# A change to a kernel

A Trainium2 kernel in raw Bass. Each change is traced through the code before it is run; then its result is given, and at the end why.

## The inputs

The reference program's inputs, by name, type and shape:

~~~text
x: float32 [6250, 128]
src: int32 [206250]
dst: int32 [206250]
edge_attr_64: float32 [206250, 64]
edge_weight: float32 [206250]
L0_gnn_Wk: float32 [128, 128]
L0_gnn_bk: float32 [128]
L0_gnn_Wm: float32 [128, 128]
L0_gnn_bm: float32 [128]
L0_gnn_Wq: float32 [128, 128]
L0_gnn_bq: float32 [128]
L0_gnn_W1: float32 [128, 128]
L0_gnn_b1: float32 [128]
L0_gnn_gamma: float32 [128]
L0_gnn_beta: float32 [128]
L0_gnn_W2: float32 [128, 128]
L0_gnn_b2: float32 [128]
L1_gnn_Wq: float32 [128, 128]
L1_gnn_bq: float32 [128]
L1_gnn_Wk: float32 [128, 128]
L1_gnn_bk: float32 [128]
L1_gnn_Wv: float32 [128, 128]
L1_gnn_bv: float32 [128]
L1_gnn_We: float32 [64, 8]
L1_gnn_be: float32 [8]
L1_gnn_Wo: float32 [128, 128]
L1_gnn_bo: float32 [128]
L2_gnn_W: float32 [4, 128, 32]
L2_gnn_a_src: float32 [4, 32, 1]
L2_gnn_a_dst: float32 [4, 32, 1]
L3_gnn_W1: float32 [128, 128]
L3_gnn_b1: float32 [128]
L3_gnn_W2: float32 [128, 128]
L3_gnn_b2: float32 [128]
~~~

## The kernel

This version passes the check below. Parts that the changes do not touch are left out, as marked.

~~~python
from contextlib import ExitStack
import concourse.bass as bass
from concourse import mybir
F32 = mybir.dt.float32
I32 = mybir.dt.int32
I16 = mybir.dt.int16
BF16 = mybir.dt.bfloat16
ALU = mybir.AluOpType
ACT = mybir.ActivationFunctionType
AX = mybir.AxisListType
P = 128
N, D, E = 6250, 128, 206250
# ... lines 13 to 18 left out
T = 1612
EP = P * T
K = 13
IT = T // K
assert EP >= E and T % (2 * K) == 0
PADN = 6271
assert N <= PADN < NPAD
NN = PADN // P + 1
# ... lines 27 to 38 left out
class Seq:
# ... lines 40 to 44 left out
    def value(self, k):
        return self.base + k if self.i is None else self.i * self.per + (self.base + k)
    def wait(self):
        self.eng.wait_ge(self.sem, self.value(self.k))
    def do(self, ins):
        self.did(ins)
        self.wait()
# ... lines 52 to 60 left out
def graph_layers_kernel(nc, A, out):
    with ExitStack() as ctx:
        def sb(name, shape, dt=F32):
            return ctx.enter_context(nc.sbuf_tensor(name, shape, dt))
        sems = {}
        def S(name):
            if name not in sems:
                sems[name] = ctx.enter_context(nc.semaphore(name))
            return sems[name]
# ... lines 70 to 73 left out
        def line(v):
            return Line(v, S("line_steps"), line_total)
        def dram(name, shape, dt=F32):
            return nc.dram_tensor(name, shape, dt).ap()
        psB = ctx.enter_context(nc.psum_tensor("psB", [P, 4, 512], F32))
        psR = ctx.enter_context(nc.psum_tensor("psR", [P, 4, 512], F32))
        psC = psR[:, 0:2, :].rearrange("p a b -> p (a b)")
        psA = psR[:, 2, :]
# ... lines 82 to 86 left out
        ident = sb("ident", [P, P])
        ones = sb("ones", [P, P])
        before = sb("before", [P, P])
        after = sb("after", [P, P])
# ... lines 91 to 100 left out
        bncol = sb("bncol", [P, 8])
        we_wide = sb("we_wide", [P, WE_AT + P])
        be_col = sb("be_col", [P, 1])
        wo_1 = sb("wo_1", [P, D])
        bo_1 = sb("bo_1", [P, D])
        w_2 = sb("w_2", [P, D + 8])
        avec = sb("avec", [P, 2, D])
        w3raw = sb("w3raw", [P, 2, D])
        w3t = sb("w3t", [P, 2, D])
        b3 = sb("b3", [P, 2, D])
        oth_i = [sb(f"oth_i{o}", [P, T + 2 * K], I32) for o in range(2)]
        restart = [sb(f"restart{o}", [P, IT, K + 1], BF16) for o in range(2)]
        ew = sb("ew", [P, T])
        endix = [sb(f"endix{o}", [P, NB], I32) for o in range(2)]
        spos = [sb(f"spos{o}", [P, NB], I32) for o in range(2)]
# ... lines 116 to 121 stand in the diff
        region = sb("region", [P, 2 * K * (WS + D)])
        rows_s = [region[:, b * K * WS:(b + 1) * K * WS].rearrange("p (t w) -> p t w", w=WS) for b in range(2)]
        rows_d = [region[:, 2 * K * WS + b * K * D:2 * K * WS + (b + 1) * K * D].rearrange("p (t w) -> p t w", w=D) for b in range(2)]
        ix_s = [sb(f"ix_s{b}", [P, K], I32) for b in range(2)]
        pay = [sb(f"pay{b}", [P, K, PW]) for b in range(2)]
        s_max = sb("s_max", [P, 8, K + 1])
        m_ext = sb("m_ext", [P, 8, K + 1])
        rst = sb("rst", [P, 8, K + 1])
        dd = sb("dd", [P, 8, K + 1])
        ww = sb("ww", [P, 8, K])
        WORK = 14900
        work = sb("work", [P, WORK])
        at = [0]
        def nb(g):
            return min(BPG, NN - g * BPG)
# ... lines 137 to 147 left out
        psrow = [w_view(K * 144) for _ in range(2)]
# ... lines 149 to 162 left out
        pcol_i = [sb(f"pcol_i{b}", [P, KE], I32) for b in range(2)]
# ... lines 164 to 166 left out
        eid_i = region[:, 2 * C:3 * C].bitcast(I32)
        HT = T // 2
        raw_src = region[:, 0:T].bitcast(I32)
        raw_dst = region[:, 2 * C:2 * C + T].bitcast(I32)
        same = region[:, 0:T]
        cmp_n = region[:, C:2 * C]
        seg_i = region[:, 3 * C:3 * C + T].bitcast(I32)
# ... lines 174 to 179 left out
        nid_i = sb("nid_i", [P, NB], I32)
        part_i = sb("part_i", [P, 8], I32)
        diag2 = sb("diag2", [P, 2, P])
        end_rows = [sb(f"end_rows{o}", [P, 2 * P]) for o in range(2)]
        ends_i = sb("ends_i", [P, 2], I32)
# ... lines 185 to 188 left out
        NB2 = IT // 2
# ... lines 190 to 192 left out
        nt_i = [sb(f"nt_i{o}", [P, NB2 + 1], I32) for o in range(2)]
# ... lines 194 to 211 left out
        next_i = sb("next_i", [P, 1], I32)
        flag_f = sb("flag_f", [P, 2])
        flag_i = sb("flag_i", [P, 1], I32)
# ... lines 215 to 221 left out
        src_rows = [work[:, 0:HT].bitcast(I16), work[:, HT:2 * HT].bitcast(I16), region[:, 2 * C + HT:2 * C + 2 * HT].bitcast(I16),
                    region[:, 3 * C + 2 * T:3 * C + 2 * T + HT].bitcast(I16), tab_flat[:, 0:HT].bitcast(I16)]
        pays = [pay0, hst2[:, :, :].rearrange("p j d -> p (j d)")[:, 0:KP * PW].rearrange("p (t w) -> p t w", w=PW)]
        payT = hst[:, :, :].rearrange("p j d -> p (j d)")[:, 0:PT * P].rearrange("p (k r) -> p k r", r=P)
        psrow_src = [stat[:, :, :, :].rearrange("p j a h -> p (j a h)")[:, b * K * 12:(b + 1) * K * 12] for b in range(2)]
        keys_dram = dram("keys_in", [2, P, C])
        sorted_dram = dram("keys_sorted", [2, P * C])
        pay_dram = dram("payload", [EP, PW])
        paya_dram = dram("payload_by_dst", [EP, PW])
        q0_t = dram("q0", [NN * P, D])
        k0_t = dram("k0", [NN * P, D])
        qm0_t = dram("qm0", [NN * P, 264])
        q1_t = dram("q1", [NN * P, D])
        kv1_t = dram("kv1", [NN * P, 2 * D])
# ... lines 236 to 241 stand in the diff
        edx_t = dram("start_ed2", [EP + NPAD, 4])
        class Pass:
            def __init__(self, name, H, dh, soft, tabs, tabd, near, W):
                self.name, self.H, self.dh, self.soft = name, H, dh, soft
                self.tabs, self.tabd, self.near, self.W = tabs, tabd, near, W
                self.o = 0 if name == "pB" else 1
                self.HF = near.shape[1] if near is not None else D
                self.made = 3 if near is not None else 2
                self.F = H * (dh + 1) if soft else D
                self.ps = dram(f"state_{name}", [EP + 1, W])
            def s(self, what):
# ... lines 253 to 258 stand in the diff
                hold = self.near is not None
                return {"free0": 1 + half, "free1": 1 + half, "prep": 3, "dotted": IT * hold, "steps": self.steps * IT,
                        "near_in0": 16 * half * hold, "near_in1": 16 * half * hold, "made": self.made * IT, "held": IT * hold,
                        "laid": 1 + IT, "carried": 1 + IT, "laid0": half, "laid1": half, "arg": exps, "decay": exps, "scanned": IT,
                        "sent0": 16 + 16 * half, "sent1": 16 + 16 * half, "ends_in0": 16 * nb_like(NG + 1 & ~1), "ends_in1": 16 * nb_like(NG | 1), "ends_ready": NG,
                        "carry_dve": 3 if self.soft else 1, "carry_pe": 3 if self.soft else 1, "carry_act": 4 * self.soft,
                        "head_in": 16 * hold, "prow_in": 16, "patched": 1,
                        "prow_out": 16}[what]
            def base(self, what):
                return sum(q.total(what) for q in passes[:passes.index(self)])
            def on(self, what, value):
                return self.s(what), value + self.base(what)
        PB = Pass("pB", H0, 0, True, k0_t, q0_t, qxb_t, 12)
        PA = Pass("pA", H0, 32, False, qm0_t, k0_t, qxa_t, D)
        P1 = Pass("p1", H1, 16, True, kv1_t, q1_t, qxa_t, 144)
        P2 = Pass("p2", H2, 32, True, h2_t, ed2_t, edx_t, 136)
# ... lines 275 to 280 stand in the diff
            q.maxima_ps = near_ps[:, 0:1024] if q.early else psC
            q.turned_ps = near_ps[:, 1024:2048] if q.early else near_ps[:, 0:1024]
        few = PB.F * (K + 1)
        PB.zt, PB.prod = spare(0, D * (K + 1)), spare(1792, K * D).rearrange("p (t f) -> p t f", f=D)
        PB.bv, PB.abig, PB.st = [spare(8448 + i * few, few) for i in range(3)]
        PB.psrow = psrow_src
        PB.steps, PB.needs = 9, [("spread_out", 16 * NN)]
        PA.steps, PA.needs = 6, [("edges_ready", 1), ("qm_out", 16 * NG), ("spread_out", 32 * NN)]
        P1.steps, P1.needs = 8, [("j1_out0", 32 * (NG + 1 >> 1)), ("j1_out1", 32 * (NG >> 1))]
        P2.steps, P2.needs = 11, [("j2_out0", 32 * (NG + 1 >> 1)), ("j2_out1", 32 * (NG >> 1))]
        P3.steps, P3.needs = 3, [("j3_out", 16 * NG)]
        PB.started = [("spread_out", 16 * NN)]
        PA.started = [("spread_out", 32 * NN)]
        SCATTER = [16 * nb_like(NG + 1 & ~1), 16 * nb_like(NG | 1)]
        P1.started = [(f"scat_out{b}", SCATTER[b]) for b in range(2)]
# ... lines 296 to 301 left out
        def constants_pool(g):
            g.memset(ident[:, :], 0.0).then_inc(S("c_fill"), 1)
# ... lines 304 to 313 left out
            g.affine_select(out=ident[:, :], in_=ident[:, :], compare_op=ALU.not_equal, fill=1.0, base=0,
# ... lines 315 to 334 left out
        def zeros_chunk_sp(sp, i):
            c = 2 * K // 2
            sp.dma_start(qxa_t[0:EP, :].rearrange("(p r) w -> p (r w)", p=P)[:, bass.ds(i * (2 * K * D), 2 * K * D)].rearrange("p (r w) -> p r w", w=2 * D),
                         zero_t[:, 0:2 * D].unsqueeze(1).to_broadcast([P, c, 2 * D])).then_inc(S("zeroed_a"), 16)
        def padding_dve(v):
            nc.vector.memset(X.bitcast(I32), PADN).then_inc(S("padded"), 1)
            nc.vector.memset(Y.bitcast(I32), PADN).then_inc(S("padded"), 1)
            nc.vector.memset(xsb[:, N // P:NB, :], 0.0).then_inc(S("padded"), 1)
            nc.vector.memset(next_i[:, :], PADN).then_inc(S("padded"), 1)
            nc.vector.memset(eps_t[:, :], EPS).then_inc(S("padded"), 1)
            nc.vector.memset(ctz[:, :], 0.0).then_inc(S("dummies"), 1)
            for o in range(2):
                nc.vector.memset(oth_i[o][:, T:T + 2 * K], 0).then_inc(S("dummies"), 1)
# ... lines 348 to 353 left out
            nc.vector.memset(seg_i[PAD_ROW:P, PAD_COL:T], PADN).then_inc(S("dummies"), 1)
            nc.vector.memset(oth_i[1][PAD_ROW:P, PAD_COL:T], PADN).then_inc(S("dummies"), 1)
# ... lines 356 to 365 left out
            q = line(v)
# ... lines 367 to 375 left out
        def loads_sp(sp):
# ... lines 377 to 387 left out
            for name, dst in (("src", X), ("dst", Y)):
                d = dst.bitcast(I32)
# ... lines 390 to 419 left out
            for q in passes:
                sp.dma_start(q.ps[EP:EP + 1, :], ctz[:, 0:q.W]).then_inc(S("dummy_rows"), 16)
            edges_in(sp, (("dst", seg_i), ("src", oth_i[1])), S("edges_in"))
        NLOADS = 6 + 6 + 3 + 3 + 3 + 2 + 1 + 6
        NDUMMY = 5
        def keys_dve(v):
            v.wait_ge(S("ends_in"), 96)
            v.wait_ge(S("consts"), CONSTS)
            q = line(v)
            srcs, dsts = X.bitcast(I32), Y.bitcast(I32)
            kb, ka = keyin[0].bitcast(I32), keyin[1].bitcast(I32)
# ... lines 431 to 450 left out
        def flag_dve(v):
            q = line(v)
# ... lines 453 to 456 left out
        def unsorted(eng):
            eng.wait_ge(S("keys_made"), 3)
            return eng.value_load(flag_i[0:1, 0:1], min_val=0, max_val=1)
# ... lines 460 to 497 left out
        def sort_dve(v, o):
# ... lines 499 to 511 left out
            def flip_signed(to, a, uppers, j):
                (t0, t1), ((lo0, _), (lo1, _)) = pairs_by_sign(to, j), pairs_by_sign(a, j)
                (_, hi0), (_, hi1) = pairs_by_sign(uppers, j)
# ... lines 515 to 571 left out
        def sort_act(act, o, lp):
            for back in range(2):
                turn = 2 * (lp - 1) + back
                for h in range(2):
# ... lines 576 to 580 left out
                    nc.scalar.copy(to, a).then_inc(S("sort_uppers"), 1)
        def sort_pe(pe, o, lp):
            n = sum(range(1, LOGC + 1)) + sum(range(1, lp)) + LOGC * (lp - 1)
            for back in range(2):
# ... lines 585 to 588 left out
                for h in range(2):
                    pe.wait_ge(S("sort_steps"), o * SORT_STEPS + steps[h])
                    for c in range(C // P):
                        if (c // 4 % 2 if back and lp > 1 else c // 8) == h:
                            ins = nc.tensor.transpose(sum_ps[:, c * P:(c + 1) * P], keys[:, c * P:(c + 1) * P], ident[:, :])
# ... lines 594 to 606 left out
        def proj_on(nm, what, value):
            before = "j1 j2 j3".split().index(nm)
            return S("proj_" + what), value + before * (NG + (what in ("tr", "ht")))
        def norm_dve(v, nm, g, q=None):
# ... lines 611 to 620 left out
        def factors_dve(v, nm, g):
            q = line(v)
# ... lines 623 to 639 left out
        def take_dve(v, nm, ncol, g):
            n, b = nb(g), g % 2
            v.wait_ge(*proj_on(nm, "mm", g + 1))
            if g > 1:
                v.wait_ge(S(f"{nm}_out{b}"), 32 * (g // 2))
                v.wait_ge(S(f"scat_out{b}"), SCATTERED.index(nm) * SCATTER[b] + 16 * nb_like(g))
# ... lines 646 to 651 left out
        def proj_turn_pe(pe, nm, g):
            pe.wait_ge(*proj_on(nm, "norm", g + 1))
            pe.wait_ge(*proj_on(nm, "ht", g + 1))
            for j in range(nb(g)):
                ins = nc.tensor.transpose(psA[:, j * P:(j + 1) * P], hst[:, j, :], ident[:, :])
# ... lines 657 to 664 left out
        def proj_act(act, nm, g):
# ... lines 666 to 668 left out
            nc.scalar.copy(hT[:, 1, 0:nb(g) * P], psA[:, 0:nb(g) * P]).then_inc(S("proj_ht"), 1)
        def proj_sp(sp, nm, tabs):
            for g in range(NG):
                sp.wait_ge(*proj_on(nm, "norm" if nm == "j3" else "tab", g + 1))
                for t, a, z in tabs:
                    src = blocks(h3_all, g) if nm == "j3" else tabs2[g % 2][:, 0:nb(g), a:z]
                    sp.dma_start(rows_of(t, g), src).then_inc(S("j3_out" if nm == "j3" else f"{nm}_out{g % 2}"), 16)
        def beside_sort_dve(v):
            flag_dve(v)
            q = line(v)
# ... lines 679 to 705 left out
        def proj0_sort_act(act):
# ... lines 707 to 710 left out
            for g in range(NG):
# ... lines 712 to 714 left out
                nc.scalar.copy(hT[:, 0, :], psB[:, 3, :]).then_inc(S("ht0"), 1)
# ... lines 716 to 726 left out
                nc.scalar.copy(near_qk[:, :, g * BPG:g * BPG + n, :], psB[:, 0:2, 0:n * D].rearrange("p k (j d) -> p k j d", d=D))
                nc.scalar.copy(tab_m[g % 2][:, 0:n, :], psB[:, 2, 0:n * D].rearrange("p (j d) -> p j d", d=D)).then_inc(S("tab0"), 1)
            for lp in range(len(BEFORE_GROUP) + 1, LOGP + 1):
                sort_act(act, 0, lp)
        def proj0_sort_pe(pe):
            pe.wait_ge(S("act_made"), 2 * NB + 5)
            for g in range(NG):
# ... lines 734 to 736 left out
                for j in range(BPG):
                    ins = nc.tensor.transpose(psB[:, 3, j * P:(j + 1) * P], hst[:, j, :], ident[:, :])
# ... lines 739 to 764 left out
        def scatter_pool(g_, nm, a, z, t):
            for g in range(NG):
                g_.wait_ge(*proj_on(nm, "tab", g + 1))
                for j in range(nb(g)):
                    k = g * BPG + j
                    g_.indirect_dma_start(t, bass.IndirectOffsetOnAxis(ap=spos[1][:, k:k + 1], axis=0), tabs2[g % 2][:, j, a:z], None)\
# ... lines 771 to 780 left out
        def dst_act(act, again):
# ... lines 782 to 786 left out
            def do(ins):
                did(ins)
                act.wait_ge(S("dst_steps"), steps[0])
# ... lines 790 to 794 left out
            did(nc.scalar.copy(seg16[1].bitcast(I16), seg_i))
            did(nc.scalar.copy(segf[1], seg_i))
            do(nc.scalar.copy(head_i[1][:, :], seg_i[:, 0:1]))
# ... lines 798 to 800 left out
            did(nc.scalar.mul(diag2[:, 0, :], ident[:, :], segf[1][:, 0:1]))
            do(nc.scalar.mul(diag2[:, 1, :], ident[:, :], segf[1][:, T - 1:T]))
            act.wait_ge(S("dst_rows"), again + 1)
            do(nc.scalar.copy(end_rows[1][:, :], psB[:, 0, 0:2 * P]))
# ... lines 805 to 810 left out
            did(nc.scalar.copy(nt_i[1][:, 0:NN], nt_q[1][:, 0:NN]))
# ... lines 812 to 817 left out
        def dst_pool(g_, again):
# ... lines 819 to 821 left out
            for j in range(NN):
                if j >= 4:
                    g_.wait_ge(S("nt_counted"), again * NN + j - 3)
                g_.indirect_dma_start(dst_rows[j % 4], None, keyrow_t[1], bass.IndirectOffsetOnAxis(ap=nt_i[1][:, j:j + 1], axis=0))\
# ... lines 826 to 833 left out
        def again_sp(sp):
            sp.wait_ge(S("nt_counted"), NN)
            sp.dma_start(raw_dst, sorted_dram[1, 0:EP].bitcast(I32).rearrange("(p t) -> p t", t=T)).then_inc(S("raw_in"), 16)
            sp.wait_ge(S("raw_in"), 16)
        def again_dve(v):
# ... lines 839 to 843 left out
            q.do(nc.vector.tensor_scalar(oth_i[1][:, 0:T], raw_dst, 0x3FFFF, 0, ALU.bitwise_and, ALU.bitwise_or))
# ... lines 845 to 855 left out
        def src_sp(sp):
            sp.dma_start(raw_src, sorted_dram[0, 0:EP].bitcast(I32).rearrange("(p t) -> p t", t=T)).then_inc(S("raw_in"), 16)
            sp.wait_ge(S("tables_made"), 2)
            sp.dma_start(keyrow_t[0], seg16[0].bitcast(I16)).then_inc(S("keyrow_out"), 16)
        def src_pe(pe):
            pe.wait_ge(S("tables_made"), 1)
            nc.tensor.matmul(psC[:, 0:2 * P], ones[:, :], diag2[:, :, :].rearrange("p a b -> p (a b)"), start=True, stop=True).then_inc(S("ends_rows"), 1)
            for g in range(NG):
# ... lines 864 to 867 left out
                if g == DST_AT:
                    pe.wait_ge(S("nt_cum"), g + 2)
                    nc.tensor.matmul(psA[:, 0:NN], down1[:, :], nt_c[1][:, 1:NN + 1], start=True, stop=False)
                    nc.tensor.matmul(psA[:, 0:NN], wrap1[:, :], nt_c[1][:, 0:NN], start=False, stop=True).then_inc(S("nt_prev"), 1)
# ... lines 872 to 878 left out
        def src_pool(g_):
# ... lines 880 to 882 left out
            for g in range(NG + ROWS_LEAD):
                if g < NG:
                    for j in range(g * BPG, g * BPG + nb(g)):
# ... lines 886 to 890 left out
                        g_.indirect_dma_start(src_rows[j % 5], None, keyrow_t[0], bass.IndirectOffsetOnAxis(ap=nt_i[0][:, j:j + 1], axis=0))\
# ... lines 892 to 894 left out
                if g >= ROWS_LEAD:
                    k = g - ROWS_LEAD
                    g_.wait_ge(S("nodes_ready"), k + 1)
                    for j in range(k * BPG, k * BPG + nb(k)):
                        g_.indirect_dma_start(qxb_t, bass.IndirectOffsetOnAxis(ap=spos[0][:, j:j + 1], axis=0), near_qk[:, 0, j, :], None).then_inc(S("spread_out"), 16)
        def spread_dst_pool(g_):
            g_.wait_ge(S("zeroed_a"), 16 * (IT // 2))
            for j in range(NN):
                g_.indirect_dma_start(qxa_t, bass.IndirectOffsetOnAxis(ap=spos[1][:, j:j + 1], axis=0), near_qk[:, 1, j, :], None).then_inc(S("spread_out"), 16)
# ... lines 904 to 919 left out
        def src_dve(v):
            q = line(v)
# ... lines 922 to 931 left out
            for h in range(2):
                q.did(nc.vector.tensor_scalar(diag2[:, h, :], ident[:, :], ends_f[:, h:h + 1], None, ALU.mult))
# ... lines 934 to 950 left out
            def rest_of_keys():
                q.did(nc.vector.tensor_copy(head_i[0][:, :], seg_i[:, 0:1]))
                q.did(nc.vector.tensor_scalar(oth_i[0][:, 0:T], raw_src, 0x1FFF, 0, ALU.bitwise_and, ALU.bitwise_or))
# ... lines 954 to 956 left out
            def dst_begins():
                v.wait_ge(S("nt_prev"), DST_AT + 2)
                begins_dve(v, q, 1, 0, NN, psA[:, 0:NN])
# ... lines 960 to 971 left out
        def masks_dve(v, q, o):
            seg, first, last = segf[o], end_rows[o][:, 0:P], end_rows[o][:, P:2 * P]
# ... lines 974 to 978 left out
            q.did(nc.vector.scalar_tensor_tensor(out=contT[o][:, :], in0=first, scalar=seg[:, T - 1:T], in1=after[:, :],
                                                 op0=ALU.is_equal, op1=ALU.mult))
            q.do(nc.vector.scalar_tensor_tensor(out=bias2[o][:, :], in0=last, scalar=seg[:, 0:1], in1=before[:, :],
# ... lines 982 to 985 left out
        def payload_in(sp, c):
# ... lines 987 to 996 left out
            for j, (a, z, k) in enumerate(parts):
# ... lines 998 to 1001 left out
                sp.dma_start(attrs[b][a:z, 0:k, :], A["edge_attr_64"][bass.ds(r, n), :].rearrange("(p t) w -> p t w", t=k)).then_inc(done, 16)
                sp.dma_start(pcol_i[b][a:z, 0:k], A["src"][bass.ds(r, n)].rearrange("(p t) -> p t", t=k)).then_inc(done, 16)
                sp.dma_start(pcol_f[b][a:z, 0:k], A["edge_weight"][bass.ds(r, n)].rearrange("(p t) -> p t", t=k)).then_inc(done, 16)
        def payload_out(sp, c):
            sp.wait_ge(S("pay_made"), c + 1)
            for t in (pay_dram, paya_dram):
                sp.dma_start(t[bass.ds(c * (P * KE), P * KE), :].rearrange("(p t) w -> p (t w)", t=KE), pays[c % 2][:, 0:KE, :].rearrange("p t w -> p (t w)")).then_inc(S(f"pay_out{c % 2}"), 16)
        PAY_AT = KE // 2 * P
        pay_ps = sum_ps[:, PAY_AT:PAY_AT + PT * P].rearrange("p (k r) -> p k r", r=P)
        def payload_pe(pe):
            def back(c):
                pe.wait_ge(S("pay_copied"), 2 * c + 2)
                for k in range(PT):
                    ins = nc.tensor.transpose(pay_ps[:, k, :], payT[:, k, :], ident[:, :])
                ins.then_inc(S("pay_mm"), 1)
            pe.wait_ge(*PB.on("prep", 3))
            for c in range(NPAY):
# ... lines 1019 to 1021 left out
                for u in range(KE // 2):
                    ins = nc.tensor.transpose(sum_ps[:, u * P:(u + 1) * P],
                                              attrs[c % 2][:, 2 * u:2 * u + 2, :].rearrange("p a w -> p (a w)"), ident[:, :])
# ... lines 1025 to 1037 left out
        def payload_act(act, c):
            if c < NPAY:
                act.wait_ge(S("attr_tr"), c + 1)
            if c:
                act.wait_ge(S("pay_mm"), 2 * c)
                nc.scalar.copy(pays[(c - 1) % 2][:, :, 2:10].rearrange("p (k t) w -> p k t w", k=PT),
# ... lines 1044 to 1048 left out
            nc.scalar.copy(attrT[:, :, :].rearrange("p a b -> p (a b)"), sum_ps[:, 0:PAY_AT])\
# ... lines 1050 to 1052 left out
            nc.scalar.copy(pays[b][:, 0:KE, 0:1].rearrange("p t w -> p (t w)"), pcol_i[b][:, :]).then_inc(S("pay_cols"), 1)
            nc.scalar.copy(pays[b][:, 0:KE, 1:2].rearrange("p t w -> p (t w)"), pcol_f[b][:, :]).then_inc(S("pay_cols"), 1)
            act.wait_ge(S("pay_cols"), c * 2 + 2)
            act.sem_inc(S("attr_free"), 1)
        def paysort_pool(g_):
            for b in range(2):
                g_.wait_ge(S(f"pay_out{b}"), 16 * NPAY)
            with g_.Fori(0, IT // 2) as i:
                for b in range(2):
# ... lines 1062 to 1064 left out
                    g_.tensor_copy(ix_s[b][:, :], oth_i[1][:, bass.ds(i * (2 * K) + b * K, K)]).then_inc(S(f"paya_ix{b}"), 1)
                    g_.wait_ge(S(f"paya_ix{b}"), i + 1)
                    g_.sem_inc(S("pool_go"), 1)
                    for k in range(K):
                        g_.indirect_dma_start(pay[b][:, k, :], None, pay_dram, bass.IndirectOffsetOnAxis(ap=ix_s[b][:, k:k + 1], axis=0))\
                          .then_inc(S(f"paya_in{b}"), 16)
        def paysort_dve(v):
            for b in range(2):
                v.sem_inc(S(f"paya_cols{b}"), 1)
            with v.Fori(0, IT // 2) as i:
                for b in range(2):
                    v.wait_ge(S(f"paya_in{b}"), i * (16 * K) + 16 * K)
                    cols = bass.ds(i * (2 * K) + b * K, K)
                    nc.vector.tensor_copy(oth_i[1][:, cols], pay[b][:, :, 0]).then_inc(S(f"paya_cols{b}"), 1)
                    nc.vector.tensor_copy(ew[:, cols], pay[b][:, :, 1]).then_inc(S(f"paya_cols{b}"), 1)
            for b in range(2):
                v.wait_ge(S(f"paya_cols{b}"), IT + 1)
        def weights_sp(sp):
            sp.wait_ge(S("ew_padded"), 1)
            edges_in(sp, (("edge_weight", ew),), S("ew_in"))
        def paysort_sp(sp):
            for b in range(2):
                sp.sem_inc(S(f"paya_out{b}"), 16)
            with sp.Fori(0, IT // 2) as i:
                for b in range(2):
                    sp.wait_ge(S(f"paya_in{b}"), i * (16 * K) + 16 * K)
                    sp.dma_start(paya_dram.rearrange("(p t) w -> p t w", t=T)[:, bass.ds(i * (2 * K) + b * K, K), :],
                                 pay[b][:, :, :]).then_inc(S(f"paya_out{b}"), 16)
            for b in range(2):
                sp.wait_ge(S(f"paya_out{b}"), 16 * (IT // 2) + 16)
        def pass_pool(g_, q):
            wd_s = q.tabs.shape[1]
            for nm in q.needs:
# ... lines 1098 to 1112 stand in the diff
            return a[:, 0:f * (K + 1)].rearrange("p (f t) -> p f t", t=K + 1)
        def head_rows(q, at=0):
            base = near_ps[:, D * (K + 1):] if q is PB else sum_ps[:, HEADS_AT:]
            return base[:, at:at + q.H * (K + 1)].rearrange("p (h t) -> p h t", t=K + 1)
        def weights_at(q, b):
            if q is P3:
                return near_ps[:, b * 512:b * 512 + K]
            return sum_ps[:, HEADS_AT:HEADS_AT + q.H * K].rearrange("p (h t) -> p h t", t=K)
        def decay_at(q, b):
            return q.abig if q is PB or q is P3 and b else q.bv
        def terms(q):
            return f_by_t(q.bv if q is PB else sum_ps, q.F)
        def pass_dve(v, q):
            H, dh, F, HF = q.H, q.dh, q.F, q.HF
            f2 = lambda a: a.rearrange("p h t -> p (h t)")
# ... lines 1128 to 1139 left out
            for b in range(2):
                nc.vector.tensor_copy(ix_s[b][:, :], oth_i[q.o][:, b * K:(b + 1) * K]).then_inc(q.s(f"free{b}"), 1)
# ... lines 1142 to 1144 left out
                nc.vector.tensor_tensor_scan(near_ps[:, 0:m], near_ps[:, 0:m], q.zt[:, 0:m], 0.0, ALU.mult, ALU.add).then_inc(q.s("held"), 1)
            def half(i, b, last):
                c = Seq(v, q.s("steps"), q.base("steps") + b * q.steps, i, 2 * q.steps)
                t0 = i * (2 * K) + b * K
                cols = bass.ds(t0, K)
                rs, rd = rows_s[b], rows_d[b]
                n = i * 2 + b
                s = head_rows(q)[:, :, 1:K + 1]
                def carried():
                    v.wait_ge(*q.on("carried", n + 1))
                def leave():
                    if q is P1:
                        c.wait()
                        v.sem_inc(q.s(f"free{b}"), 1)
                        return
# ... lines 1160 to 1166 stand in the diff
                    nc.vector.tensor_tensor(q.prod, rs[:, :, 0:D], hv[:, :, 1:K + 1].rearrange("p f t -> p t f"), ALU.mult).then_inc(q.s("dotted"), 1)
                    v.wait_ge(*q.on("dotted", n + 1))
                    if q is not PB:
                        carried()
                    c.did(nc.vector.tensor_reduce(s.rearrange("p h t -> p t h"), q.prod.rearrange("p t (h d) -> p t h d", h=H), AX.X, ALU.add))
                if q is PB:
                    leave()
                if q is PA:
                    c.wait()
                    c.did(nc.vector.tensor_tensor(heads(ww, q), s, rs[:, :, 2 * D:2 * D + H].rearrange("p t h -> p h t"), ALU.subtract))
                if q is P1:
                    v.wait_ge(S(f"bias_in{b}"), i * 16 + 16)
                    c.wait()
                    c.do(nc.vector.scalar_tensor_tensor(out=s, in0=s, scalar=float(dh) ** -0.5, in1=pay[b][:, :, 2:2 + H].rearrange("p t h -> p h t"),
# ... lines 1181 to 1188 left out
                if q.soft:
# ... lines 1190 to 1195 left out
                    if q is P1:
                        v.wait_ge(q.own("restarts"), n + 2)
                    else:
                        c.did(nc.vector.tensor_copy(rsh[:, :, 1:K + 1], restart[q.o][:, bass.ds(n, 1), 1:K + 1].to_broadcast([P, H, K])))
# ... lines 1200 to 1206 left out
                if q.soft or q is PA:
                    c.wait()
                    v.sem_inc(q.s("arg"), 1)
                    if not last:
                        hold_rows(n + 1)
                    elif q.early:
                        maxima_dve(v, q, line(v))
# ... lines 1214 to 1217 left out
                if q is P3:
# ... lines 1219 to 1239 left out
            for i in range(IT // 2 - 1):
                for b in range(2):
                    half(i, b, False)
            for b in range(2):
                half(IT // 2 - 1, b, b == 1)
        def near_rows_act(act, q, i, b):
# ... lines 1246 to 1249 left out
            nc.scalar.copy(f_by_t(q.zt, q.HF)[:, :, 1:K + 1].rearrange("p f t -> p t f"), rows_d[b][:, :, :].rearrange("p t w -> p (t w)")[:, 0:K * q.HF].rearrange("p (t f) -> p t f", f=q.HF))\
              .then_inc(q.s("made"), 1)
        def near_start_act(act, q, i, b):
            n = i * 2 + b
            if isinstance(i, int) and i == 0 and b == 0:
                act.wait_ge(*q.on("head_in", 16))
                nc.scalar.copy(f_by_t(q.zt, q.HF)[:, :, 0:1], head[:, 0:q.HF].unsqueeze(2)).then_inc(q.s("made"), 1)
            else:
                act.wait_ge(*q.on("dotted", n))
                nc.scalar.copy(f_by_t(q.zt, q.HF)[:, :, 0:1], f_by_t(near_ps, q.HF)[:, :, K:K + 1]).then_inc(q.s("made"), 1)
            act.wait_ge(*q.on("made", n * 3 + 2))
            nc.scalar.activation(f_by_t(near_ps, q.HF), restart[q.o][:, bass.ds(n, 1), :].to_broadcast([P, q.HF, K + 1]), ACT.Exp).then_inc(q.s("made"), 1)
        def plain_decay_act(act, q, i, b):
            n = i * 2 + b
            return nc.scalar.activation(f_by_t(decay_at(q, b), q.F), restart[q.o][:, bass.ds(n, 1), :].to_broadcast([P, q.F, K + 1]), ACT.Exp)
        def restarts_act(act, q, n):
            nc.scalar.copy(heads(rst, q)[:, :, 1:K + 1], restart[q.o][:, bass.ds(n, 1), 1:K + 1].to_broadcast([P, q.H, K])).then_inc(q.own("restarts"), 1)
        def next_rows_act(act, q, i, b):
            nc.scalar.copy(ix_s[b][:, :], oth_i[q.o][:, bass.ds(i * (2 * K) + b * K + 2 * K, K)]).then_inc(q.own(f"next{b}"), 1)
        def weighted_act(act, q, i, b):
            nc.scalar.copy(weights_at(q, b), cnt[:, bass.ds(i * (2 * K) + b * K, K)]).then_inc(q.s("made"), 1)
            plain_decay_act(act, q, i, b).then_inc(q.s("made"), 1)
        def pass_act(act, q):
# ... lines 1273 to 1278 left out
            def two(i, last):
                for b in range(2):
                    n = i * 2 + b
                    final = last and b
                    if q.near is not None and q is not PB and not final:
                        near_start_act(act, q, i + b, 1 - b)
                    if q is P1 and not last:
# ... lines 1286 to 1303 left out
                    if q.near is not None and not last:
# ... lines 1305 to 1308 left out
                    act.wait_ge(*q.on(f"sent{b}", i * 16 + 16))
                    pr = q.psrow[b][:, 0:K * W].rearrange("p (t w) -> p t w", w=W)
                    if q is P1:
                        nc.scalar.copy(head_rows(q)[:, :, 0:1], heads(m_ext, q)[:, :, K:K + 1])
                    nc.scalar.copy(bvh.rearrange("p h j t -> p (h j) t")[:, :, 0:1], stv[:, :, K:K + 1]).then_inc(q.s("carried"), 1)
                    ins = nc.scalar.copy(pr[:, :, 0:F], stv[:, :, 1:K + 1].rearrange("p f t -> p t f"))
                    if q.soft:
                        ins = nc.scalar.copy(pr[:, :, F:F + H], heads(m_ext, q)[:, :, 1:K + 1].rearrange("p h t -> p t h"))
                    if q is PB:
                        ins = nc.scalar.copy(pr[:, :, F + H:F + H + 1].rearrange("p t w -> p (t w)"), cnt[:, bass.ds(i * (2 * K) + b * K, K)])
# ... lines 1319 to 1321 left out
            if q is P1:
                for b in range(2):
                    act.sem_inc(q.own(f"next{b}"), 1)
                nc.scalar.copy(head_rows(q)[:, :, 0:1], heads(m_ext, q)[:, :, K:K + 1]).then_inc(q.own("restarts"), 1)
# ... lines 1326 to 1330 left out
            else:
                weighted_act(act, q, 0, 0)
            for i in range(IT // 2 - 1):
                two(i, False)
            two(IT // 2 - 1, True)
            if q is PB:
                payload_act(act, NPAY)
        def pass_store(sp, q, i, b):
            sp.wait_ge(*q.on(f"laid{b}", i + 1))
            sp.dma_start(q.ps[0:EP, :].rearrange("(p t) w -> p (t w)", t=T)[:, bass.ds(i * (2 * K * q.W) + b * K * q.W, K * q.W)],
                         q.psrow[b][:, 0:K * q.W]).then_inc(q.s(f"sent{b}"), 16)
        def bias_load(sp, n, b):
            sp.dma_start(pay[b][:, :, :].rearrange("p t w -> p (t w)"),
                         paya_dram.rearrange("(p t) w -> p (t w)", t=T)[:, bass.ds(n * (2 * K * PW) + b * K * PW, K * PW)])\
              .then_inc(S(f"bias_in{b}"), 16)
# ... lines 1346 to 1351 stand in the diff
            if q.near is not None:
                for nm in q.started:
                    sp.wait_ge(S(nm[0]), nm[1])
            for b in range(2):
                if q.near is not None:
                    near_load(sp, q, 0, b)
                if q is P1:
                    bias_load(sp, 0, b)
            def two(i, last):
                if q is PB:
                    zeros_chunk_sp(sp, i)
                for b in range(2):
                    if not last and q.near is not None:
                        sp.wait_ge(*q.on("made", i * 6 + (3 * b + 1)))
                        near_load(sp, q, i + 1, b)
                    if not last and q is P1:
                        sp.wait_ge(S(f"bias_used{b}"), i + 1)
                        bias_load(sp, i + 1, b)
                    if q is PB and not b and i + 2 < NPAY:
                        payload_in(sp, i + 2)
                    if q is PB and b and i:
                        payload_out(sp, i - 1)
                    pass_store(sp, q, i, b)
                if q is PB and last:
                    payload_out(sp, i)
            if q is PB:
                payload_in(sp, 0)
                payload_in(sp, 1)
            peeled = 2 if q is PB else 1
            for i in range(IT // 2 - peeled):
                two(i, False)
            for i in range(IT // 2 - peeled, IT // 2):
                two(i, i == IT // 2 - 1)
        def maxima_dve(v, q, c):
            dw = q.dwide[:, 0:q.H * P].rearrange("p (h r) -> p h r", h=q.H)
            c.do(nc.vector.tensor_tensor(dw, ident[:, :].unsqueeze(1).to_broadcast([P, q.H, P]),
                                         heads(m_ext, q)[:, :, K:K + 1].to_broadcast([P, q.H, P]), ALU.mult))
            v.sem_inc(q.s("carry_dve"), 1)
        def carry_dve(v, q):
            H, dh, F = q.H, q.dh, q.F
            c = line(v)
            stv = q.st[:, 0:F * (K + 1)].rearrange("p (f t) -> p f t", t=K + 1)
            if not q.early:
                v.wait_ge(*q.on("laid", IT + 1))
# ... lines 1396 to 1435 left out
        def carry_pool(g_, q):
            for b in range(2):
                g_.wait_ge(*q.on(f"sent{b}", 16 * (IT // 2) + 16))
            at = bass.IndirectOffsetOnAxis(ap=patch_i[q.o][:, 0:1], axis=0)
# ... lines 1440 to 1442 left out
        def carry_pe(pe, q):
# ... lines 1444 to 1452 left out
            for h in range(H):
                ins = nc.tensor.transpose(q.turned_ps[:, h * P:(h + 1) * P], q.wwide[:, h * P:(h + 1) * P], ident[:, :])
# ... lines 1455 to 1462 left out
        def carry_act(act, q):
# ... lines 1464 to 1469 left out
            nc.scalar.copy(q.dwide[:, 0:n], q.turned_ps[:, 0:n]).then_inc(q.s("carry_act"), 1)
# ... lines 1471 to 1473 left out
        def ends_pool(g_, q):
            g_.wait_ge(*q.on("prow_out", 16))
            g_.wait_ge(S("dummy_rows"), 16 * NDUMMY)
            for g in range(NG + 1):
                if g < NG:
                    for j in range(g * BPG, g * BPG + nb(g)):
                        g_.indirect_dma_start(ends(q)[:, j, :], None, q.ps, bass.IndirectOffsetOnAxis(ap=endix[q.o][:, j:j + 1], axis=0))\
# ... lines 1481 to 1507 left out
        def bias_dve(v, b, q=None):
            (q or line(v)).do(nc.vector.tensor_tensor(xsb[:, :, :], xsb[:, :, :], b[:, :].unsqueeze(1).to_broadcast([P, NB, D]), ALU.add))
        def end0_dve(v):
            c = line(v)
# ... lines 1512 to 1542 left out
        def end0_pe(pe):
            for g in range(NG):
# ... lines 1545 to 1547 left out
                for j in range(nb(g)):
                    ins = nc.tensor.transpose(psA[:, j * P:(j + 1) * P], ends(PA)[:, g * BPG + j, :], ident[:, :])
# ... lines 1550 to 1568 left out
        def end0_act(act):
            for g in range(NG):
                n = nb(g) * P
                act.wait_ge(S("e0_tr"), g + 1)
                nc.scalar.copy(hT[:, 0, 0:n], psA[:, 0:n]).then_inc(S("e0_at"), 1)
# ... lines 1574 to 1634 left out
        def end1_pe(pe):
            def turn(g):
                pe.wait_ge(S("e1_steps"), g * 3 + 3)
                for j in range(nb(g)):
                    ins = nc.tensor.transpose(psD[:, j * P:(j + 1) * P], vals[:, j, :], ident[:, :])
# ... lines 1640 to 1659 left out
        def end1_act(act):
            def turned(g):
                act.wait_ge(S("end_tr"), g + 2)
                nc.scalar.copy(hT[:, 0, 0:nb(g) * P], psD[:, 0:nb(g) * P]).then_inc(S("end_at"), 1)
# ... lines 1664 to 1670 left out
        def weights3_pe(pe):
            pe.wait_ge(S("loaded"), 16 * NLOADS)
            pe.wait_ge(S("consts"), CONSTS)
            for j in range(2):
                ins = nc.tensor.transpose(psA[:, j * P:(j + 1) * P], w3raw[:, j, :], ident[:, :])
            ins.then_inc(S("pe_made"), 1)
            pe.wait_ge(S("act_made"), 2 * NB + 3)
        def weights3_act(act):
            act.wait_ge(S("pe_made"), 2)
            nc.scalar.copy(w3t[:, :, :].rearrange("p a b -> p (a b)"), psA[:, 0:2 * P]).then_inc(S("act_made"), 1)
        def end3_dve(v):
            q = P3
            q3 = line(v)
# ... lines 1684 to 1709 left out
        def end3_pe(pe):
            for g in range(NG):
                pe.wait_ge(S("e3_factors"), g * 2 + 2)
                for u, t in ((0, hst), (1, tab)):
                    for j in range(nb(g)):
                        ins = nc.tensor.transpose(psB[:, u, j * P:(j + 1) * P], t[:, j, 0:D], ident[:, :])
# ... lines 1716 to 1723 left out
        def end3_act(act):
            for g in range(NG):
                n = nb(g) * P
                act.wait_ge(S("end_tr"), g + (NG + 2))
                nc.scalar.copy(hT[:, :, 0:n], psB[:, 0:2, 0:n]).then_inc(S("end_at"), 1)
        def end3_sp(sp):
            sp.wait_ge(S("j3_out"), 16 * NG)
            sp.wait_ge(*P3.on("laid", IT + 1))
# ... lines 1732 to 1743 left out
        def _(sp):
# ... lines 1745 to 1748 left out
                sort_sp(sp, 1)
                again_sp(sp)
            with sp.If(unsorted(sp) < 1):
                sp.sem_inc(S("keyrow_out"), 16)
                sp.sem_inc(S("raw_in"), 16)
            src_sp(sp)
            pass_sp(sp, PB)
            stats_sp(sp)
            for b in range(2):
                sp.wait_ge(S(f"pay_out{b}"), 16 * NPAY)
            with sp.If(unsorted(sp) > 0):
                paysort_sp(sp)
            pass_sp(sp, PA)
            with sp.If(unsorted(sp) < 1):
# ... lines 1763 to 1772 stand in the diff
            constants_pool(g_)
            dst_pool(g_, 0)
            with g_.If(unsorted(g_) > 0):
                dst_pool(g_, 1)
            src_pool(g_)
            pass_pool(g_, PB)
            spread_dst_pool(g_)
            carry_pool(g_, PB)
            ends_pool(g_, PB)
            with g_.If(unsorted(g_) > 0):
                paysort_pool(g_)
            pass_pool(g_, PA)
            carry_pool(g_, PA)
            ends_pool(g_, PA)
# ... lines 1787 to 1794 left out
            pass_pool(g_, P3)
            carry_pool(g_, P3)
            ends_pool(g_, P3)
        @block.vector
        def _(v):
            padding_dve(v)
            keys_dve(v)
            sort_dve(v, 0)
            with v.If(unsorted(v) > 0):
                sort_dve(v, 1)
                again_dve(v)
            src_dve(v)
            pass_dve(v, PB)
            carry_dve(v, PB)
            stats_dve(v)
            with v.If(unsorted(v) > 0):
                paysort_dve(v)
# ... lines 1812 to 1817 stand in the diff
            pass_dve(v, P1)
            carry_dve(v, P1)
            end1_dve(v)
            pass_dve(v, P2)
            carry_dve(v, P2)
            end2_dve(v)
            with v.If(unsorted(v) < 1):
                v.wait_ge(S("ew_in"), 48)
            pass_dve(v, P3)
            carry_dve(v, P3)
            end3_dve(v)
        @block.scalar
        def _(act):
            norm0_act(act)
            weights3_act(act)
            dst_act(act, 0)
            proj0_sort_act(act)
            with act.If(unsorted(act) > 0):
                for lp in range(1, LOGP + 1):
                    sort_act(act, 1, lp)
                again_act(act)
            with act.If(unsorted(act) < 1):
                no_again_act(act)
# ... lines 1841 to 1846 stand in the diff
            pass_act(act, P1)
            carry_act(act, P1)
            end1_act(act)
            pass_act(act, P2)
            carry_act(act, P2)
            end2_act(act)
            pass_act(act, P3)
            carry_act(act, P3)
            end3_act(act)
        @block.tensor
        def _(pe):
            flag_pe(pe)
            weights3_pe(pe)
            dst_pe(pe, 0)
            proj0_sort_pe(pe)
            with pe.If(unsorted(pe) > 0):
                for lp in range(1, LOGP + 1):
                    sort_pe(pe, 1, lp)
                dst_pe(pe, 1)
# ... lines 1866 to 1871 stand in the diff
            end1_pe(pe)
            carry_pe(pe, P2)
            carry_pe(pe, P3)
            end3_pe(pe)
_INS = ["x", "src", "dst", "edge_attr_64", "edge_weight",
        "L0_gnn_Wk", "L0_gnn_bk", "L0_gnn_Wm", "L0_gnn_bm", "L0_gnn_Wq", "L0_gnn_bq", "L0_gnn_W1", "L0_gnn_b1",
        "L0_gnn_gamma", "L0_gnn_beta", "L0_gnn_W2", "L0_gnn_b2",
        "L1_gnn_Wq", "L1_gnn_bq", "L1_gnn_Wk", "L1_gnn_bk", "L1_gnn_Wv", "L1_gnn_bv", "L1_gnn_We", "L1_gnn_be", "L1_gnn_Wo", "L1_gnn_bo",
        "L2_gnn_W", "L2_gnn_a_src", "L2_gnn_a_dst", "L3_gnn_W1", "L3_gnn_b1", "L3_gnn_W2", "L3_gnn_b2"]
def kernel(**inputs):
    import numpy as _np
    import concourse.bacc as _bacc
    from concourse import mybir as _mybir
    from concourse.bass_utils import run_bass_kernel_spmd as _run
    nc = _bacc.Bacc("TRN2", target_bir_lowering=False, num_devices=1)
    arrays, args = {}, {}
    for name in _INS:
        a = _np.ascontiguousarray(inputs[name])
        arrays[f"in_{name}_dram"] = a
        args[name] = nc.dram_tensor(f"in_{name}_dram", a.shape, _mybir.dt.from_np(a.dtype), kind="ExternalInput").ap()
# ... lines 1892 to 1895 left out
~~~

## The check

Each version is built for the chip and then run in the instruction-level simulator with its race detector on. The run must end, and the outputs must be finite and agree with the reference within bounds. A version can fail by a data race, a semaphore race, a deadlock, NaN or inf, wrong values, a read of memory that it has not written, or a refusal by the build. The simulator fills memory that was never written with NaN and refuses most reads of bytes that still belong to an earlier tile.

## Change 1, to the kernel above

~~~diff
--- before.py
+++ after.py
@@ -116,6 +116,8 @@
         head_i = [sb(f"head_i{o}", [P, 1], I32) for o in range(2)]
         patch_i = [sb(f"patch_i{o}", [P, 1], I32) for o in range(2)]
         head = sb("head", [P, D])
+        numbers_f = sb("numbers_f", [P, IT // 4])
+        numbers_i = sb("numbers_i", [IT // 4, P], I32)
         bias2 = [sb(f"bias2_{o}", [P, P]) for o in range(2)]
         contT = [sb(f"contT{o}", [P, P]) for o in range(2)]
         WS = 264
@@ -236,6 +238,8 @@
         h2_t = dram("h2", [NN * P, D + 4])
         ed2_t = dram("ed2", [NN * P, 4])
         x3_t = dram("x3", [NN * P, D])
+        numbers_t = dram("numbers_ahead", [IT // 4, P], I32)
+        ahead_t = dram("rows_ahead", [IT // 4, P, 264])
         keyrow_t = [dram(f"keyrow{o}", [P, T], I16) for o in range(2)]
         qxb_t = dram("start_rows_by_src", [EP + NPAD, D])
         qxa_t = dram("start_rows_by_dst", [EP + NPAD, D])
@@ -253,6 +257,9 @@
                 return S(f"pass_{what}")
             def own(self, what):
                 return S(f"{self.name}_{what}")
+            def rows(self, b, value):
+                i = passes.index(self)
+                return S(f"rows{b}_{i % 3}"), value + (i // 3) * 16 * K * (IT // 2)
             def total(self, what):
                 half = IT // 2
                 exps = IT if self.soft or self is PA else 0
@@ -275,6 +282,7 @@
         P3 = Pass("p3", 1, D, False, x3_t, None, None, D)
         passes = [PB, PA, P1, P2, P3]
         for q in passes:
+            q.ahead = q is P3
             q.bv, q.abig, q.st, q.psrow, q.zt, q.prod = bv, abig, st, psrow, zt, prod
             q.early = q in (P1, P2)
             q.dwide, q.wwide = (zt[:, 0:1024], prod_flat[:, 0:1024]) if q.early else (work[:, 0:1024], work[:, 1024:2048])
@@ -1098,15 +1106,26 @@
                 g_.wait_ge(S(nm[0]), nm[1])
             if q.near is not None:
                 g_.indirect_dma_start(head[:, 0:q.HF], None, q.tabd, bass.IndirectOffsetOnAxis(ap=head_i[q.o][:, 0:1], axis=0)).then_inc(q.s("head_in"), 16)
-            with g_.Fori(0, IT // 2) as i:
+            def pair(i, short):
                 for b in range(2):
                     g_.wait_ge(*q.on(f"free{b}", i + 1))
                     if q is P1:
                         g_.wait_ge(q.own(f"next{b}"), i + 1)
                     g_.sem_inc(S("pool_go"), 1)
-                    for k in range(K):
+                    for k in range(K - (short and b)):
                         g_.indirect_dma_start(rows_s[b][:, k, 0:wd_s], None, q.tabs, bass.IndirectOffsetOnAxis(ap=ix_s[b][:, k:k + 1], axis=0))\
-                          .then_inc(q.own(f"rows{b}"), 16)
+                          .then_inc(q.rows(b, 0)[0], 16)
+            if q.ahead:
+                pair(0, False)
+                pair(1, False)
+                with g_.Fori(1, IT // 4) as j:
+                    pair(j * 2, False)
+                    pair(j * 2 + 1, True)
+            else:
+                with g_.Fori(0, IT // 2) as i:
+                    pair(i, False)
+        def gathered(q, i, b):
+            return 16 * (K * (i + 1) - (b * ((i + 1) // 2 - 1) if q.ahead and i > 0 else 0))
         def heads(t, q):
             return t[:, 0:q.H, :]
         def f_by_t(a, f):
@@ -1160,7 +1179,9 @@
                     c.did(nc.vector.tensor_copy(ix_s[b][:, :], oth_i[q.o][:, bass.ds(t0 + 2 * K, K)]))
                     c.wait()
                     v.sem_inc(q.s(f"free{b}"), 1)
-                v.wait_ge(q.own(f"rows{b}"), i * (16 * K) + 16 * K)
+                v.wait_ge(*q.rows(b, gathered(q, i, b)))
+                if q.ahead and b and i % 2 and i > 1:
+                    v.wait_ge(S("ahead_in"), 16 * (i // 2))
                 if q.near is not None:
                     v.wait_ge(*q.on("held", n + 1))
                 if q in (PB, PA, P1):
@@ -1346,6 +1367,48 @@
         def near_load(sp, q, i, b):
             sp.dma_start(rows_d[b][:, :, :].rearrange("p t w -> p (t w)")[:, 0:K * q.HF],
                          q.near[0:EP, :].rearrange("(p t) w -> p (t w)", t=T)[:, bass.ds(i * (2 * K * q.HF) + b * K * q.HF, K * q.HF)]).then_inc(q.s(f"near_in{b}"), 16)
+        LAST = 4 * K - 1
+        PART = P // 4
+        def numbers_dve(v):
+            line(v).do(nc.vector.tensor_copy(numbers_f[:, :], oth_i[1][:, LAST:T:4 * K]))
+            v.sem_inc(S("numbers"), 1)
+        def numbers_pe(pe):
+            pe.wait_ge(S("numbers"), 1)
+            nc.tensor.transpose(psA[0:IT // 4, 0:P], numbers_f[:, :], ident[:, :]).then_inc(S("numbers"), 1)
+        def numbers_act(act):
+            act.wait_ge(S("numbers"), 2)
+            nc.scalar.copy(numbers_i[:, :], psA[0:IT // 4, 0:P]).then_inc(S("numbers"), 1)
+        def numbers_sp(sp):
+            sp.wait_ge(S("numbers"), 3)
+            sp.dma_start(numbers_t, numbers_i[:, :]).then_inc(S("numbers"), 16)
+            sp.wait_ge(S("numbers"), 19)
+        def rows_ahead_sp(sp, q, j, part):
+            a = part * PART
+            numbers = nc.values_load_multi_w_load_instructions(numbers_t[j:j + 1, a:a + PART],
+                                                               engines=(mybir.EngineType.SP,), min_val=0, max_val=PADN)[1]
+            for r in range(PART):
+                sp.dma_start(ahead_t[j, a + r:a + r + 1, 0:q.tabs.shape[1]], q.tabs[bass.ds(numbers[r], 1), :]).then_inc(S("rows_ahead"), 16)
+        def ahead_in_sp(sp, q, j):
+            sp.wait_ge(S("rows_ahead"), j * (16 * P))
+            sp.wait_ge(*q.on("free1", j * 2 + 2))
+            wd = q.tabs.shape[1]
+            sp.dma_start(rows_s[1][:, K - 1, 0:wd], ahead_t[j, :, 0:wd]).then_inc(S("ahead_in"), 16)
+        def pass_ahead_sp(sp, q):
+            for b in range(2):
+                sp.sem_inc(q.s(f"sent{b}"), 16)
+            for nm in q.needs:
+                sp.wait_ge(S(nm[0]), nm[1])
+            def four(j, first, last):
+                for part in range(4):
+                    if part == 2 and not first:
+                        ahead_in_sp(sp, q, j)
+                    if not last:
+                        rows_ahead_sp(sp, q, j + 1, part)
+                    pass_store(sp, q, j * 2 + part // 2, part % 2)
+            four(0, True, False)
+            for j in range(1, IT // 4 - 1):
+                four(j, False, False)
+            four(IT // 4 - 1, False, True)
         def pass_sp(sp, q):
             for b in range(2):
                 sp.sem_inc(q.s(f"sent{b}"), 16)
@@ -1763,10 +1826,11 @@
                 weights_sp(sp)
             proj_sp(sp, "j1", [(q1_t, 0, D), (kv1_t, D, 3 * D)])
             pass_sp(sp, P1)
+            numbers_sp(sp)
             proj_sp(sp, "j2", [(h2_t, 0, D + 4), (ed2_t, D + 4, D + 8)])
             pass_sp(sp, P2)
             proj_sp(sp, "j3", [(x3_t, 0, D)])
-            pass_sp(sp, P3)
+            pass_ahead_sp(sp, P3)
             end3_sp(sp)
         @block.gpsimd
         def _(g_):
@@ -1812,6 +1876,7 @@
             with v.If(unsorted(v) < 1):
                 nc.vector.memset(ew[PAD_ROW:P, PAD_COL:T], 0.0).then_inc(S("ew_padded"), 1)
             v.sem_inc(S("edges_ready"), 1)
+            numbers_dve(v)
             pass_dve(v, PA)
             carry_dve(v, PA)
             end0_dve(v)
@@ -1841,6 +1906,7 @@
             src_act(act)
             pass_act(act, PB)
             carry_act(act, PB)
+            numbers_act(act)
             pass_act(act, PA)
             carry_act(act, PA)
             end0_act(act)
@@ -1866,6 +1932,7 @@
             src_pe(pe)
             payload_pe(pe)
             carry_pe(pe, PB)
+            numbers_pe(pe)
             carry_pe(pe, PA)
             end0_pe(pe)
             carry_pe(pe, P1)
~~~

### Trace

1. The diff, hunk by hunk.
 - SBUF: new `numbers_f` [128, 31] F32 and `numbers_i` [31, 128] I32, that is 124 + 512 bytes per partition.
 - DRAM: new `numbers_t` [31, 128] and `ahead_t` [31, 128, 264].
 - `Pass.rows`: the semaphores `rows{b}_{i % 3}` with a base replace the per-pass `rows{b}`.
 - `q.ahead` is true for P3 only.
 - `pass_pool`: `pair(i, short)`; the last gather of b = 1 is dropped for odd i from 3 in P3. `gathered` gives the count.
 - `pass_dve`: waits on the new rows count, and on `ahead_in` for odd i > 1, b = 1.
 - Helpers `numbers_*` touch `psA`, `numbers_f`, `numbers_i`, `numbers_t` and semaphore `numbers`. `rows_ahead_sp`, `ahead_in_sp` and `pass_ahead_sp` touch `ahead_t`, `rows_s[1]` and the semaphores `rows_ahead` and `ahead_in`.
 - SP: `numbers_sp` after P1, `pass_ahead_sp` for P3. DVE, ACT and PE: one helper each, ahead of PA's part.

2. Semaphore reuse. The passes are indexed PB 0, PA 1, P1 2, P2 3, P3 4. P2 shares with PB and P3 with PA, on a base of 16·13·62 = 12896. PA adds exactly 13 gathers × 62 × 16 = 12896 per b, and DVE waits for that last value. Could a P3 gather fill a PA wait? Pool starts P3 only after `j3_out`, which follows DVE's work after PA. Closed by `P3.needs`. Distinct names fall from ten to six and three are added, so the count shrinks by one.

3. Rows counts in P3, b = 1. Pool: i = 0, 1, 2 give 13 each, i = 3 gives 12. `gathered(3, 1)` = 16·(52 − 1) = 816, and Pool has issued 13·3 + 12 = 51. At i = 4: 65 − (5//2 − 1) = 64, and Pool has 64. At i = 61: 806 − 30 = 776, and Pool has 806 − 30 short pairs. For b = 0, `short and b` is 0. `i` is a Python integer in `pass_dve`. The counts agree.

4. Which row is moved? `LAST` = 51, so `oth_i[1][:, 51:1612:52]` has 31 columns, the last being 1611. Column 51 + 52j is chunk 4j + 3, offset 12, so i = 2j + 1, b = 1, k = 12. That is the gather Pool drops. P3 has `o` = 1, the same table. The index is right.

5. Making the numbers. `numbers_dve` copies int32 to fp32; values up to 6271 are exact. It uses `line(v).do`, which waits for the copy before `v.sem_inc(S("numbers"), 1)`. In the unsorted case the copy stands after `paysort_dve`, which waits for its own columns. PE waits for 1 and transposes into 31 partitions of `psA`, 128 columns, one bank. ACT waits for 2 and copies PSUM to SBUF, which is legal for it. SP waits for 3, stores, and waits for 19. Each step of `numbers` has one producer.

6. Can `psA` collide with PA's sums? The definition of `sum_ps` is left out, so an overlap is possible. ACT issues `numbers_act` before `pass_act(PA)`, and DVE's first PA row work waits on `held`, whose scan takes its input from ACT's `made` copies. The Trainium skill's PSUM page gives ACT a strict FIFO queue. PA's PSUM writes therefore come after ACT's read. Before the write, PE waits for DVE, which has passed the PB carry. The printed lines show no overlap in time.

7. Register loads and row addresses. `numbers_t[j:j+1, a:a+PART]` gives 32 values, read on SP after `numbers` reached 19. The maximum is 6271 and `x3_t` has 49·128 = 6272 rows, so `bass.ds(numbers[r], 1)` stays inside. `x3_t` is complete by the `needs` wait on `j3_out`. How many registers the builder can hold at once is not shown. The last `rows_ahead` value is 30·128·16 = 61440, below 65536.

8. Final copy into `rows_s[1]`. `ahead_in_sp` waits for `free1` at 2j + 2, the value Pool uses for pair i = 2j + 1. It writes slot k = 12 while Pool writes 0 to 11. DVE then waits for `ahead_in` ≥ 16·(i // 2) = 16j. One increment of 16 comes per j, and the next copy is behind another `free1`, so that count is exact.

9. Deadlock? In `four(j)` SP stores (2j, 0) and (2j, 1), then runs `ahead_in_sp`. `free1` = 2j + 2 comes from DVE's half (2j, 1), which needs only `ahead_in` of the previous j. Half (2j + 1, 0) needs nothing from the new copy. ACT's `sent` waits name stores already issued. For j = 30 `last` skips the preparation, and the stores end at i = 61. No cycle appears.

10. Does the `rows_ahead` wait name the DMAs of group j? The write is `sp.dma_start(ahead_t[j, a + r:a + r + 1, ...], ...).then_inc(S("rows_ahead"), 16)` and the wait is `sp.wait_ge(S("rows_ahead"), j * (16 * P))`.
 - `four(0)`: parts 0 to 3 issue group 1, 128 DMAs, 2048 in all.
 - `four(1)`: part 0 issues 32 DMAs of group 2, and part 1 issues 32 more. Part 2 then runs `ahead_in_sp(1)`, waiting for 2048. By then 192 DMAs, worth 3072, have been issued on this one semaphore.
 - `four(15)`: the wait is 30720 and 31744 has been issued.
 - `four(29)`: the wait is 59392 and 60416 has been issued. `four(30)` has no group 31, so only its wait of 61440 is exact.

11. Could something else keep the 64 extra DMAs from counting? Between them and the wait stand `pass_store` calls, with waits on `laid`; these do not name any row DMA. No other line waits on `rows_ahead`. The Trainium skill's DMA page says completion is not FIFO per issuing engine, and that with two DMAs in flight on one semaphore a later one's increments can fill an earlier one's count. So, by the counts alone, 2048 can be met by 64 DMAs of group 2 and 64 of group 1, or by partial increments. The copy that follows reads all of `ahead_t[1, :, 0:128]`.

12. Is it a fault of numbers or only of ordering? In practice the group 1 rows were issued many stores earlier, so values would usually be right. By the count alone the ordering is still unproved: it can be met by different increments. The unchanged code keeps separate semaphores per buffer (`sent{b}`, `near_in{b}`, `{nm}_out{g % 2}`), waiting for the exact sum issued so far on each.

13. Weighing. The indices, counts, handshakes and PSUM use hold. The one fault is likely the shared `rows_ahead` semaphore, first met in `four(1)`, since SP's program order fixes the over-issue. An unordered read of `ahead_t` would be its consequence, so the data race ranks behind the semaphore race. The forecast is that the race detector reports a semaphore race at the `rows_ahead` wait. What remains for a pass is that the detector takes DMAs of one SP queue as completing in order.

Verdict before the run: it fails with a semaphore race (chance of passing: 14 in 100).

### Result

The version failed with a data race.

~~~text
PsumBankConflict: PSUM bank conflict (core 0): DVE WRITE(psR) and the earlier PE WRITE(psR) both use PSUM bank 6, partitions 0-31, and nothing orders them: the earlier instruction is PE instruction #1817 and engine DVE is only synchronized with PE instructions through #1816.
Prior Instruction I-94566 :  PE Matmult wait:S[numbers]>=1 out=[dt.float32@psR_set+1024:[[2048, 31], [1, 128]]] in=[dt.float32@ident_set:[[128, 128], [1, 128]], dt.float32@numbers_f_set:[[31, 128], [1, 31]]] start_tensor_calc=True stop_tensor_calc=True is_transpose=True tile_size=(128, 32) tile_position=(0, 0)  update:S[numbers]++1
Current Instruction I-65872 : DVE Memset out=[dt.float32@psR_set:[[2048, 128], [14, 128]]] mode=Const constant=0  update:S[pass_prep]++1
~~~

## Trying a fix

The message sets `numbers_pe`'s transpose into `psA` (`psR` plus 1024, bank 6; PE #1817) against a DVE memset of `psR`: 128 elements, step 14, updating `pass_prep`. It reaches element 1778, so it crosses bank 6. It is likely the left-out preparation of PA. DVE raises `numbers` to 1 and runs on into `pass_dve(v, PA)`; PE, known only through #1816, then writes, and ACT reads. Step 6 ordered the later scan, not this memset. DVE must wait for ACT's increment, value 3, which covers PE's write too; the end of `numbers_dve` gives that before any PA work. The doubt of steps 10 to 13 is also met: `rows_ahead` waits for 2048 with 3072 issued. Alternate groups get separate semaphores.

~~~diff
--- before.py
+++ after.py
@@ -1373,4 +1373,5 @@
             line(v).do(nc.vector.tensor_copy(numbers_f[:, :], oth_i[1][:, LAST:T:4 * K]))
             v.sem_inc(S("numbers"), 1)
+            v.wait_ge(S("numbers"), 3)
         def numbers_pe(pe):
             pe.wait_ge(S("numbers"), 1)
@@ -1388,7 +1389,7 @@
                                                                engines=(mybir.EngineType.SP,), min_val=0, max_val=PADN)[1]
             for r in range(PART):
-                sp.dma_start(ahead_t[j, a + r:a + r + 1, 0:q.tabs.shape[1]], q.tabs[bass.ds(numbers[r], 1), :]).then_inc(S("rows_ahead"), 16)
+                sp.dma_start(ahead_t[j, a + r:a + r + 1, 0:q.tabs.shape[1]], q.tabs[bass.ds(numbers[r], 1), :]).then_inc(S(f"rows_ahead{j % 2}"), 16)
         def ahead_in_sp(sp, q, j):
-            sp.wait_ge(S("rows_ahead"), j * (16 * P))
+            sp.wait_ge(S(f"rows_ahead{j % 2}"), (j + 1) // 2 * (16 * P))
             sp.wait_ge(*q.on("free1", j * 2 + 2))
             wd = q.tabs.shape[1]
~~~

The wait for 3 orders PE's write and ACT's read before DVE's PA work. ACT and PE need nothing later from DVE, and SP's 16 follows the three counted increments. Group j is number (j + 1) // 2 of its parity, so each row wait is exact, at most 30720; the next group of that parity starts after it. One semaphore more gives ten against the original ten. The risk is a further fault in P3, or a left-out user of `psR`. Chance of passing: 77 in 100.

The patched version passed the check.

The run confirms that the patched version passes; it was not run on a chip. The wait for 3 cures the bank fault and gives up DVE's overlap with PE's transpose and ACT's copy. That the memset prepares PA rests on a left-out line, as the try says. The alternating semaphores make the `rows_ahead` waits exact by their counts, but this does not show that the check needed them.

## Why change 1 failed

The PSUM page asks for a semaphore guard per bank and quadrant, not per address. Before the change no transpose into `psA` stood between PB's carry and PA's preparation on PE's printed path.

A chip is exposed too: TensorE and VectorE accesses to one bank and quadrant at the same time are not arbitrated. A memset before ACT's read could put zeros into nine columns of the row numbers, and a transpose after the memset would overwrite prepared zeros. How the timing falls on a chip was not run.

For the row DMAs, the rule is that a wait by its count alone proves a group landed only if no uncounted increment can fill its count; nothing orders completion across DMA engines.

The trace in hindsight. Step 6 asked the right question and closed it falsely: "PA's PSUM writes therefore come after ACT's read". That DVE's row work waits on `held` is true, but the step took the row loop for DVE's first PSUM access in PA. ACT's FIFO orders only ACT's own instructions and does not hold DVE.

The memset line is left out, but `"prep": 3` is printed, and the message's memset of `psR` updates `pass_prep`, which points to a preparation of PSUM ahead of the loop. In the failing version `numbers_dve` has no wait after its increment.

The counts of steps 10 and 11 hold. Step 13's "The one fault" was wrong, and so was its forecast of the first report: the failing run was stopped by the bank conflict.

To carry over. When an added helper hands a PSUM bank to PE and ACT, check that the next access by any other engine to that bank and quadrant is ordered after the chain's last use of it. That includes the engine which started the chain, and preparation before a loop. Another engine's FIFO helps only through a wait on something that it signals after its use.
